# A change to a kernel

A Trainium2 kernel in raw Bass. Each change is traced through the code before it is run; then its result is given, and at the end why.

## The inputs

From the reference program:

~~~python
kernel_name = 'mk_flamingo_gated_d1_seqx_r4_1dc17b'
~~~

The reference program's inputs, by name, type and shape:

~~~text
x: float32 [4, 1024, 256]
ctx_1024: float32 [4, 77, 256]
g_xattn: float32 [1]
g_ffn: float32 [1]
L0_xattn_Wq: float32 [256, 256]
L0_xattn_bq: float32 [256]
L0_xattn_Wk: float32 [256, 256]
L0_xattn_bk: float32 [256]
L0_xattn_Wv: float32 [256, 256]
L0_xattn_bv: float32 [256]
L0_xattn_Wo: float32 [256, 256]
L0_xattn_bo: float32 [256]
L0_ffn_w_router: float32 [256, 8]
L0_ffn_w1: float32 [8, 256, 1024]
L0_ffn_b1: float32 [8, 1024]
L0_ffn_w2: float32 [8, 1024, 256]
L0_ffn_b2: float32 [8, 256]
~~~

## The kernel

This version passes the check below. Parts that the changes do not touch are left out, as marked.

~~~python
from contextlib import ExitStack
import concourse.bass as bass
from concourse import mybir
F32 = mybir.dt.float32
F16 = mybir.dt.float16
BF16 = mybir.dt.bfloat16
I32 = mybir.dt.int32
U32 = mybir.dt.uint32
ALU = mybir.AluOpType
ACT = mybir.ActivationFunctionType
AX = mybir.AxisListType
P = 128
BATCH, SEQ, D = 4, 1024, 256
KEYS = 77
HEADS = 16
DH = D // HEADS
E = 8
HID = 1024
TOKENS = BATCH * SEQ
LN_EPS = 1e-5
KC = D // P
HC = HID // P
PAIR = 2 * P
PAIRS = TOKENS // PAIR
PAIRS_PER_BATCH = SEQ // PAIR
TILES = TOKENS // P
BAND = 2 * DH
BANDS = P // BAND
SCORES = HEADS * KEYS
QUAD = 4 * KEYS
PCH = -(-SCORES // P)
VW = DH + 1
# ... lines 33 to 41 stand in the diff
MAX_TILES = TOKENS * 2 // SLOTS + E - 1
EARLY_TILES = 4
EARLY_PAIRS = 10
LATE_TILES = MAX_TILES - EARLY_TILES
assert EARLY_PAIRS * 4 * 128 > (EARLY_TILES - 1) * SLOTS + E * (SLOTS - 1)
FULL_TILES = MAX_TILES - 2 * (E - 1)
RUNS = 2 * E
REGION = TOKENS + SLOTS
# ... lines 50 to 80 stand in the diff
        return
    eng.wait_ge(sem, value)
def settled(eng, sem, item, per=1, part=None):
    ready(eng, sem, item, per, part)
    eng.nop(nofuse=True)
# ... lines 86 to 92 stand in the diff
    return 0 <= i < TILES
def pipeline(even, odd, first=-2):
    for j in range(first, PAIRS):
        even(j)
        odd(j)
def setup_phase(nc, t, k):
    banks = k.banks
    with ExitStack() as ctx:
        def sb(name, shape, dt=F32):
# ... lines 102 to 108 stand in the diff
        ctx_t = sb("ctx_t", [P, KC, BATCH * KEYS])
        key_hi, key_lo = (sb(n, [P, KC, BATCH * KEYS], F16) for n in ("key_hi", "key_lo"))
        bias_rows = sb("bias_rows", [E * HC + 3 * KC, P])
        head_mask = sb("head_mask", [P, P // DH], F16)
        odd_head = sb("odd_head", [P, 2])
        iota_i = sb("iota_i", [P, E], I32)
# ... lines 115 to 154 stand in the diff
                              t["L0_ffn_b1"].rearrange("e (m p) -> (e m) p", p=P)).then_inc(ld_bias, 16)
                for i, b in enumerate(("bq", "bk")):
                    act.dma_start(bias_rows[n_bias + KC * i:n_bias + KC * (i + 1), :].rearrange(
                        "c (r q) -> c r q", q=BAND),
                        t["L0_xattn_" + b].rearrange("(r c q) -> c r q", c=KC, q=BAND)).then_inc(ld_bias, 16)
# ... lines 160 to 162 left out
                for c in range(KC):
                    act.activation(ctx_t[:, c], banks[:, c, 0:BATCH * KEYS], ACT.Copy).then_inc(ctx_sb, 1)
                act.wait_ge(bias_done, 1)
                act.activation(k.bias_t[:], banks[:, 2, 0:n_bias + 3 * KC], ACT.Copy).then_inc(bias_sb, 1)
                act.wait_ge(bias_sb, 1)
                for c in range(KC):
# ... lines 169 to 183 stand in the diff
                pool.memset(k.ones[:], 1.0).then_inc(made, 1)
                pool.memset(head_mask[:], 1.0).then_inc(made, 1)
                pool.wait_ge(made, 3)
                pool.affine_select(out=k.ident[:], in_=k.ident[:], compare_op=ALU.not_equal, fill=1.0, base=0,
                                   pattern=[[-1, P]], channel_multiplier=1).then_inc(made, 1)
                pool.affine_select(out=k.before[:], in_=k.ones[:], compare_op=ALU.is_gt, fill=0.0, base=0,
                                   pattern=[[1, P]], channel_multiplier=-1).then_inc(made, 1)
                pool.affine_select(out=head_mask[:], in_=head_mask[:], compare_op=ALU.is_ge, fill=0.0, base=0,
                                   pattern=[[-DH, P // DH]], channel_multiplier=1).then_inc(made, 1)
# ... lines 193 to 196 left out
                pool.wait_ge(made, 6)
                pool.affine_select(out=head_mask[:], in_=head_mask[:], compare_op=ALU.is_ge, fill=0.0, base=DH - 1,
                                   pattern=[[DH, P // DH]], channel_multiplier=-1).then_inc(made, 1)
                pool.iota(iota_i[:], pattern=[[1, E]], base=0, channel_multiplier=0).then_inc(made, 1)
                pool.iota(iota_j[:], pattern=[[1, MAX_TILES + 1]], base=0, channel_multiplier=0).then_inc(made, 1)
                pool.iota(k.token_no[:], pattern=[[P, TOKENS // P]], base=0, channel_multiplier=1).then_inc(made, 1)
                pool.memset(k.minus_half[:], -0.5).then_inc(made, 1)
                pool.memset(k.seen[:], 0.0).then_inc(made, 1)
                pool.memset(k.pad_rows[:], 0.0).then_inc(made, 1)
                pool.wait_ge(made, 13)
                pool.iota(k.pad_rows[:, :, ROW - 1:ROW].bitcast(I32), pattern=[[P, SB], [1, 1]], base=TOKENS,
                          channel_multiplier=1).then_inc(made, 1)
                pool.wait_ge(made, 14)
                pool.tensor_copy(k.ident_bf[:], k.ident[:]).then_inc(made, 1)
# ... lines 211 to 223 stand in the diff
                pool.wait_ge(top_made, 2)
                pool.affine_select(out=k.spread_top[0:HEADS], in_=k.spread_top[0:HEADS], compare_op=ALU.is_ge, fill=0.0,
                                   base=0, pattern=[[1, PCH * P]], channel_multiplier=-KEYS).then_inc(top_made, 1)
                pool.wait_ge(top_made, 3)
                pool.affine_select(out=k.spread_top[0:HEADS], in_=k.spread_top[0:HEADS], compare_op=ALU.is_ge, fill=0.0,
                                   base=KEYS - 1, pattern=[[-1, PCH * P]], channel_multiplier=KEYS).then_inc(top_made, 1)
# ... lines 230 to 299 stand in the diff
                pe.wait_ge(ld_ctx, 16)
                for c in range(KC):
                    for b in range(BATCH):
# ... lines 303 to 352 stand in the diff
def tile_exists(tile):
    return not isinstance(tile, int) or 0 <= tile < MAX_TILES
def tile_pipeline(eng, step, first):
    for s in range(first, LOOP_TILES.start):
# ... lines 357 to 361 left out
        step(s // 2, s % 2)
def main_phase(nc, t, k, out, routed):
    S, T, V = k.banks[:, 0:4], k.banks[:, 4:7], k.banks[:, 7]
# ... lines 365 to 371 stand in the diff
    H = k.banks[:, 4:8]
    X_T = NORM
    Y = [PROJ, TURN]
    x_rows = t["x"].rearrange("b s d -> (b s) d").rearrange("(j t p) d -> j p t d", t=2, p=P)
    out_rows = out[0:TOKENS, :].rearrange("(j t p) d -> j p t d", t=2, p=P)
    with ExitStack() as ctx:
        def sb(name, shape, dt=F32):
            return ctx.enter_context(nc.sbuf_tensor(name, shape, dt))
        def sem(name):
            return ctx.enter_context(nc.semaphore(name))
        x_in, prob, row, pos, scat, x_in_ld = k.x_in, k.prob, k.row, k.pos, k.scat, k.x_in_ld
        q_hi, q_lo, x_norm, xn_t = k.q_hi, k.q_lo, k.x_norm, k.xn_t
        stats, mv, var_eps, rstd, neg_mean = k.stats, k.mv, k.var_eps, k.rstd, k.neg_mean
        top, top_t = k.top, k.top_t
        x_res = sb("x_res", [P, 2, 2, D])
        attn_t = sb("attn_t", [P, KC, PAIR])
# ... lines 388 to 394 stand in the diff
        best = sb("best", [P, 2, E])
        best_i = sb("best_i", [P, 2, E], U32)
        l_shift = sb("l_shift", [P, 2, E])
# ... lines 398 to 429 left out
        y = prob_t[:].rearrange("p c n -> p (c n)")[:, 0:2 * SB * D].rearrange("p (i b d) -> p i b d", i=2, b=SB)
        b2_b = k.arena[:, 0:E * D].rearrange("p (e d) -> p e d", e=E)
        meta = sb("meta", [P, 2, SB, E + 1])
        place = sb("place", [P, 2, E])
# ... lines 434 to 440 stand in the diff
            sem(n) for n in ("score_ps", "top_ps", "x2t_ps", "pt_ps", "av_ps", "logit_ps", "ot_ps", "wo_ps", "rank_ps"))
        top_t_sb, x2t_sb, pt_sb, prob_abs, ot_sb, router_exp, w_hi, norm2 = (
            sem(n) for n in ("top_t_sb", "x2t_sb", "pt_sb", "prob_abs", "ot_sb", "router_exp", "w_hi", "norm2"))
        top_sb, den_sb, attn_sb, x2_sb, stats2, router, places = (
            sem(n) for n in ("top_sb", "den_sb", "attn_sb", "x2_sb", "stats2", "router", "places"))
        factors2, res_bo, row_sb, w_lo = (sem(n) for n in ("factors2", "res_bo", "row_sb", "w_lo"))
        ROUTER_OPS = 12
        PLACE_OPS = 5
        count_ps, plan_consts, plan, early_plan = (sem(n) for n in ("count_ps", "plan_consts", "plan", "early_plan"))
        PLAN_OPS = 21
        EARLY_OPS = 15
        b2_ld = sem("b2_ld")
        x_row, row_ld = k.x_row, k.row_ld
        added = [sem(f"added{i}") for i in range(2)]
        xt_done, x_hi_sb, x_lo_sb = sem("xt_done"), sem("x_hi_sb"), sem("x_lo_sb")
        hid_ps, hid_sb, h_hi_sb, h_lo_sb = (sem(n) for n in ("hid_ps", "hid_sb", "h_hi_sb", "h_lo_sb"))
        y_ps, y_bias, y_sb, meta_sb = (sem(n) for n in ("y_ps", "y_bias", "y_sb", "meta_sb"))
        def expert(eng, tile):
            if isinstance(tile, int) and tile < EARLY_TILES:
                eng.wait_ge(early_plan, EARLY_OPS)
            elif isinstance(tile, int) and tile == EARLY_TILES:
                eng.wait_ge(plan, PLAN_OPS)
# ... lines 463 to 465 left out
        with nc.Block() as block:
            @block.sync
            def _(sp):
                def even(j):
# ... lines 470 to 488 stand in the diff
                        ready(sp, x2_st[(j - 1) % 2], (j - 1) // 2 - 1, 16)
                        sp.dma_start(x_res[:, (j - 1) % 2], x_rows[j - 1]).then_inc(x_res_ld[(j - 1) % 2], 16)
                def load_tile(j, pj):
                    ready(sp, xt_done, j - 2)
                    ready(sp, meta_sb, j - 2)
                    load_rows(sp, k, routed, j, pj)
                def step(m, par):
                    j, mj, pj = item(m, par, 2)
                    if isinstance(j, int) and j == FULL_TILES_LOADED:
                        sp.wait_ge(k.pads, 16 * (E + 1))
                    if tile_exists(j):
                        load_tile(j, pj)
                    if isinstance(j, int) and j == EARLY_TILES:
                        for e in range(E):
# ... lines 503 to 509 stand in the diff
                for i in range(ROWS_HELD):
                    sp.wait_ge(scat[i], 64 * len(range(i, EARLY_PAIRS, ROWS_HELD)))
                load_rows(sp, k, routed, 0, 0)
                even(PAIRS)
                odd(PAIRS)
                sp.wait_ge(score_ps, 4 * TILES)
# ... lines 516 to 520 left out
                sp.wait_ge(wo_ps, PAIRS)
# ... lines 522 to 610 left out
                    pool.wait_ge(added[i], 16 * SB * ((MAX_TILES + 1 - i) // 2))
            @block.scalar
            def _(act):
# ... lines 614 to 623 stand in the diff
                    act.activation(top_t[:], MAX_T, ACT.Copy).then_inc(top_t_sb, 1)
                def exponentials(i):
                    ready(act, av_ps, i - 1)
                    for g, (first, n) in enumerate(CHUNK_GROUPS):
                        ready(act, pt_ps, i, 3, g + 1)
                        act.activation(prob_t[:, first:first + n, :].rearrange("p c n -> p (c n)"), T[:, g, 0:n * P],
                                       ACT.Exp, scale=DH ** -0.5).then_inc(pt_sb, 1)
                def copy_normalised(j):
                    ready(act, xt_ps, j)
                    ready(act, q_ps, j - 1)
                    act.activation(xn_t[:].rearrange("p c n -> p (c n)"), NORM, ACT.Copy).then_inc(xt_sb, 1)
# ... lines 635 to 668 left out
                def high_rows(j):
# ... lines 670 to 672 left out
                    act.activation(x_hi.rearrange("p c n -> p (c n)"), X_T, ACT.Copy).then_inc(x_hi_sb, 1)
# ... lines 674 to 682 left out
                def even(j):
                    i = 2 * j
# ... lines 685 to 691 stand in the diff
                        copy_top(i - 1)
                    if follows(j + 1):
                        ready(act, q_ps, j + 1)
                        ready(act, score_ps, i - 1, 4)
                        for c in range(KC):
                            act.activation(q_hi[:, (j + 1) % 2, c], PROJ[:, c * PAIR:(c + 1) * PAIR], ACT.Identity,
                                           bias=k.bias_t[:, n_bias + c:n_bias + c + 1]).then_inc(q_sb, 1)
# ... lines 699 to 702 left out
                    if token_tile(i - 1):
                        exponentials(i - 1)
                def odd(j):
# ... lines 706 to 714 stand in the diff
                    if exists(j):
                        high_half(j, 1)
                    if exists(j + 2):
                        copy_normalised(j + 2)
# ... lines 719 to 1075 left out
            def _(pe):
# ... lines 1077 to 1092 left out
                def scores(i):
# ... lines 1094 to 1096 left out
                    for c in range(KC):
                        for n, (rows, keys) in enumerate(((q_hi, k.keys_hi), (q_hi, k.keys_lo), (q_lo, k.keys_hi))):
                            for r in range(BANDS):
                                band = slice(r * BAND, (r + 1) * BAND)
                                mm = pe.matmul(S[:, r, c * 2 * KEYS:(c + 1) * 2 * KEYS],
                                               rows[band, j % 2, c, tile * P:(tile + 1) * P],
                                               keys[band, b, c].rearrange("p a n -> p (a n)"),
# ... lines 1104 to 1115 stand in the diff
                            ready(pe, prob_abs, i)
                        for c in range(n):
                            pe.matmul(T[:, g, c * P:(c + 1) * P], prob[:, i % 2, (first + c) * P:(first + c + 1) * P],
                                      k.ident[:], is_transpose=True, start=(c == 0), stop=False, skip_group_check=True)
                        if g == 0:
                            ready(pe, top_t_sb, i)
                        for c in range(n):
                            mm = pe.matmul(T[:, g, c * P:(c + 1) * P], k.spread_top[:, (first + c) * P:(first + c + 1) * P],
                                           top_t[:], start=False, stop=(c == n - 1), skip_group_check=True)
                        mm.then_inc(pt_ps, 1)
# ... lines 1126 to 1132 stand in the diff
                        for c in range(start, start + size):
                            first, n = chunk_heads(c)
                            mm = pe.matmul(V[:, first * VW:(first + n) * VW], prob_t[:, c, :], k.v_rows[:, b, c, 0:n * VW],
                                           start=(c == 0), stop=(c == PCH - 1), skip_group_check=True)
                    mm.then_inc(av_ps, 1)
                def turn_pair(dst, src, done):
                    for c in range(KC):
                        for tile in range(2):
                            mm = pe.transpose(dst[:, c * PAIR + tile * P:c * PAIR + (tile + 1) * P],
                                              src[:, tile, c * P:(c + 1) * P], k.ident[:])
                    mm.then_inc(done, 1)
                def turn_normalised(j):
                    ready(pe, norm1, j, 2)
                    ready(pe, xt_sb, j - 1)
                    turn_pair(NORM, x_norm, xt_ps)
# ... lines 1148 to 1159 left out
                def turn_rows(j):
                    ready(pe, norm2, j, 2)
                    ready(pe, ot_sb, min(j + 1, PAIRS - 1), KC)
                    turn_pair(TURN, row[:, j % ROWS_HELD, :, 0:D], x2t_ps)
# ... lines 1164 to 1228 left out
                            second_layer(j, e, pj, b)
                def even(j):
                    i = 2 * j
# ... lines 1232 to 1244 stand in the diff
                        ready(pe, xt_sb, j + 1)
                        for o in range(KC):
                            for c in range(KC):
                                mm = pe.matmul(PROJ[:, o * PAIR:(o + 1) * PAIR], k.wq_t[:, c, o * P:(o + 1) * P],
                                               xn_t[:, c], start=(c == 0), stop=(c == KC - 1))
                        mm.then_inc(q_ps, 1)
                    if exists(j - 2):
                        turn_attention(j - 2)
                    if token_tile(i - 1):
                        turn_probs(i - 1)
                def odd(j):
                    i = 2 * j + 1
# ... lines 1257 to 1262 stand in the diff
                        turn_top(i - 1)
                    ready(pe, prob_abs, min(i, TILES - 1))
                    if exists(j - 3):
                        turn_rows(j - 3)
# ... lines 1267 to 1309 left out
def load_rows(sp, k, routed, tile, par):
    at = sp.value_load(k.row_of[0:1, bass.ds(tile, 1)], min_val=0, max_val=E * REGION)
    sp.dma_start(k.x_row[:, par], routed[bass.ds(at, SLOTS), :].rearrange("(t p) r -> p t r", p=P))\
        .then_inc(k.row_ld[par], 16)
def gated_cross_attention_and_experts(nc, t, out):
    k = Kept()
    with ExitStack() as ctx:
        def sb(name, shape, dt=F32):
            return ctx.enter_context(nc.sbuf_tensor(name, shape, dt))
        k.banks = ctx.enter_context(nc.psum_tensor("banks", [P, 8, 512], F32))
        k.w1_hi, k.w1_lo = (sb(n, [P, E, KC, HID], F16) for n in ("w1_hi", "w1_lo"))
        k.w2_hi, k.w2_lo = (sb(n, [P, E, HC, D], F16) for n in ("w2_hi", "w2_lo"))
        k.ident = sb("ident", [P, P])
        k.ones = sb("ones", [P, P], BF16)
        k.before = sb("before", [P, P], BF16)
        k.bias_t = sb("bias_t", [P, E * HC + 3 * KC])
        k.gates = sb("gates", [P, 2])
        k.expert_no = sb("expert_no", [P, E])
        k.tile_no = sb("tile_no", [P, MAX_TILES + 1])
        k.region_of = sb("region_of", [P, E])
        k.seen = sb("seen", [P, E], BF16)
        k.pad_rows = sb("pad_rows", [P, SB, ROW])
        k.row = sb("row", [P, ROWS_HELD, 2, ROW])
# ... lines 1333 to 1335 left out
        k.row_of = sb("row_of", [P, MAX_TILES + 1], I32)
        k.x_row = sb("x_row", [P, 2, SB, ROW])
        k.row_ld = [ctx.enter_context(nc.semaphore(f"row_ld{i}")) for i in range(2)]
# ... lines 1339 to 1345 stand in the diff
                return attn_ctx.enter_context(nc.sbuf_tensor(name, shape, dt))
            k.wq_t, k.wo_t = (k.x_row[:, i].rearrange("p b r -> p (b r)")[:, 0:KC * D].rearrange(
                "p (c n) -> p c n", c=KC) for i in range(2))
            k.arena = sba("arena", [P, 2 * KC * PAIR + 2 * BATCH * KC * KEYS])
            lent = k.arena[:].bitcast(F16)
            k.keys_hi, k.keys_lo = (
                lent[:, i * BATCH * KC * 2 * KEYS:(i + 1) * BATCH * KC * 2 * KEYS].rearrange(
                    "p (b c i k) -> p b c i k", b=BATCH, c=KC, i=2) for i in range(2))
# ... lines 1354 to 1359 stand in the diff
            k.spread_top = sba("spread_top", [P, PCH * P], BF16)
            k.v_area = sba("v_area", [P, HC * SLOTS])
            k.v_rows = k.v_area[:, 0:BATCH * PCH * VCOLS].rearrange("p (b c n) -> p b c n", b=BATCH, c=PCH)
# ... lines 1363 to 1375 left out
            k.stats1, k.factors1, k.norm1, k.xt_ps, k.xt_sb, k.q_ps, k.q_sb, k.q_lo_sb = (
                attn_ctx.enter_context(nc.semaphore(n))
# ... lines 1378 to 1398 left out
~~~

## The check

Each version is built for the chip and then run in the instruction-level simulator with its race detector on. The run must end, and the outputs must be finite and agree with the reference within bounds. A version can fail by a data race, a semaphore race, a deadlock, NaN or inf, wrong values, a read of memory that it has not written, or a refusal by the build. The simulator fills memory that was never written with NaN and refuses most reads of bytes that still belong to an earlier tile.

## Change 1, to the kernel above

~~~diff
--- before.py
+++ after.py
@@ -33,9 +33,10 @@
 CHUNK_GROUPS = ((0, 4), (4, 4), (8, PCH - 8))
 FACTOR_OPS = (3, 4)
 ROWS_HELD = 3
-POOL_PIECES = 4
-EARLY_PIECES = 13
-LATE_PIECES = 17
+SHIFTS = KEYS + 2 * P
+CHUNK_BANKS = ((4, (1, 3)), (5, (4, 6)), (6, (7, 0, 2)), (7, (5, 8, 9)))
+HEAD_PAIRS = 2
+HALF_LAYER = KC * HID // 2
 VCOLS = 3 * VW
 SLOTS = 256
 SB = SLOTS // P
@@ -50,31 +51,17 @@
 ROUTED = E * REGION + SLOTS
 ROW = D + E + 1
 W_SCALE = 64.0
+LENDING = slice(E - 3, E)
 def chunk_heads(c):
     first = P * c // KEYS
     return first, min((P * c + P - 1) // KEYS, HEADS - 1) - first + 1
 def chunk_rows(c):
     return min(P, SCORES - P * c)
-def value_pieces():
-    pieces = []
-    for h in range(HEADS):
-        row = h * KEYS
-        while row < (h + 1) * KEYS:
-            c = row // P
-            n = min((c + 1) * P, (h + 1) * KEYS) - row
-            pieces.append((h, c, row - h * KEYS, row - c * P, n))
-            row += n
-    return pieces
-def values_with_ones(k):
-    return k.prob[0:KEYS, 1, 0:BATCH * HEADS * VW].rearrange("k (b h w) -> k b h w", b=BATCH, h=HEADS)
-def place_values(eng, k, pieces, placed):
-    for h, c, key, part, n in pieces:
-        col = (h - chunk_heads(c)[0]) * VW
-        eng.dma_start(k.v_rows[part:part + n, :, c, col:col + VW],
-                      values_with_ones(k)[key:key + n, :, h, :]).then_inc(placed, 16)
-def values_placed(eng, k):
-    eng.wait_ge(k.v_placed[0], 16 * (len(value_pieces()) - POOL_PIECES))
-    eng.wait_ge(k.v_placed[1], 16 * POOL_PIECES)
+def load_stage(sp, t, k, j, half):
+    w = (t["L0_ffn_w1"], t["L0_ffn_w2"])[j % 2][j // 2]
+    rows = w.shape[0] // 2
+    sp.dma_start(k.stage[:, half].rearrange("p (c n) -> p c n", n=w.shape[1]),
+                 w[half * rows:(half + 1) * rows].rearrange("(c p) n -> p c n", p=P)).then_inc(k.stage_ld[half], 16)
 def ready(eng, sem, item, per=1, part=None):
     value = item * per + (per if part is None else part)
     if isinstance(value, int) and value <= 0:
@@ -86,7 +73,7 @@
 def exists(pair):
     return 0 <= pair < PAIRS
 def follows(pair):
-    return 0 < pair < PAIRS
+    return HEAD_PAIRS <= pair < PAIRS
 def item(m, par, shift):
     return 2 * m + (par + shift), m + (par + shift) // 2, (par + shift) % 2
 def token_tile(i):
@@ -102,7 +89,7 @@
             return ctx.enter_context(nc.sbuf_tensor(name, shape, dt))
         def sem(name):
             return ctx.enter_context(nc.semaphore(name))
-        lent = k.w1_lo[:].rearrange("p e c n -> p (e c n)").bitcast(F32)
+        lent = k.w1_lo[:, LENDING].rearrange("p e c n -> p (e c n)").bitcast(F32)
         w_raw = lent[:, 0:4 * KC * D].rearrange("p (w c d) -> p w c d", w=4, c=KC)
         wk_t, wv_t = (lent[:, i * KC * D:(i + 1) * KC * D].rearrange("p (c d) -> p c d", c=KC) for i in (4, 5))
         ctx_raw = sb("ctx_raw", [KEYS, BATCH, D])
@@ -115,40 +102,45 @@
         iota_j = sb("iota_j", [P, MAX_TILES + 1], I32)
         bo_b = sb("bo_b", [P, D])
         g_b = sb("g_b", [P, 2])
-        v_aug = values_with_ones(k)
         x_rows = t["x"].rearrange("b s d -> (b s) d").rearrange("(j t p) d -> j p t d", t=2, p=P)
+        x_norm = (k.x_norm, k.x_norm_1)
+        xn_t = (k.xn_t, k.xn_t_1)
+        WK, WV, WQ, WO = 4, 5, 6, 0
+        XT, QT = (3, 7), (2, 6)
         ld_w = [sem(f"ld_w{i}") for i in range(4)]
         ld_ctx, ld_bias, ld_g, ld_bo, ld_wr = (
             sem(n) for n in ("ld_ctx", "ld_bias", "ld_g", "ld_bo", "ld_wr"))
         made = sem("made")
         consts = sem("consts")
         wt_done = sem("wt_done")
-        wt_sb = sem("wt_sb")
+        wk_sb, wq_sb, wv_sb, wo_sb = (sem(n) for n in ("wk_sb", "wq_sb", "wv_sb", "wo_sb"))
         ctx_done, ctx_sb = sem("ctx_done"), sem("ctx_sb")
         bias_done, bias_sb = sem("bias_done"), sem("bias_sb")
         key_done, key_sb = sem("key_done"), sem("key_sb")
-        v_done, v_sb = sem("v_done"), sem("v_sb")
+        v_done = sem("v_done")
         tanh_sb = sem("tanh_sb")
         spread, key_lo_sb = sem("spread"), sem("key_lo_sb")
-        top_made, top_copied = sem("top_made"), sem("top_copied")
+        top_made = sem("top_made")
         n_bias = E * HC
-        weights = ["Wk", "Wv", "Wq", "Wo"]
-        turned = [wk_t, wv_t, k.wq_t, k.wo_t]
-        def spread_keys(dve, half, out, c):
-            for i in range(2):
-                dve.tensor_scalar(out[:, :, c, i], half[:, c].rearrange("p (b k) -> p b k", k=KEYS),
-                                  odd_head[:, i:i + 1], None, ALU.mult).then_inc(spread, 1)
         with nc.Block() as block:
             @block.sync
             def _(sp):
+                def load_weight(i, name):
+                    sp.dma_start(w_raw[:, i], t["L0_xattn_" + name].rearrange("(c p) i -> p c i", p=P))\
+                        .then_inc(ld_w[i], 16)
+                def load_rows(j):
+                    sp.dma_start(k.x_in[:, j % 2], x_rows[j]).then_inc(k.x_in_ld[j % 2], 16)
                 sp.dma_start(ctx_raw[:], t["ctx_1024"].rearrange("b k d -> k b d")).then_inc(ld_ctx, 16)
-                for i, w in enumerate(weights):
-                    sp.dma_start(w_raw[:, i], t["L0_xattn_" + w].rearrange("(c p) i -> p c i", p=P)).then_inc(ld_w[i], 16)
-                for j in range(2):
-                    sp.dma_start(k.x_in[:, j], x_rows[j]).then_inc(k.x_in_ld[j], 16)
-                sp.wait_ge(consts, 2)
-                sp.wait_ge(v_sb, BATCH // 2)
-                place_values(sp, k, value_pieces()[POOL_PIECES:EARLY_PIECES], k.v_placed[0])
+                load_weight(0, "Wk")
+                load_rows(0)
+                load_weight(1, "Wq")
+                load_rows(1)
+                load_weight(2, "Wv")
+                load_weight(3, "Wo")
+                load_stage(sp, t, k, 0, 0)
+                load_stage(sp, t, k, 0, 1)
+                sp.wait_ge(k.norm1, 2)
+                load_rows(2)
             @block.scalar
             def _(act):
                 act.dma_start(bias_rows[0:n_bias, :],
@@ -169,15 +161,34 @@
                     act.wait_ge(key_done, c + 1)
                     act.activation(key_hi[:, c], banks[:, c, 0:BATCH * KEYS], ACT.Identity,
                                    bias=k.bias_t[:, n_bias + KC + c:n_bias + KC + c + 1]).then_inc(key_sb, 1)
+                act.wait_ge(wt_done, 2)
+                for c in range(KC):
+                    act.activation(
+                        k.wq_t[:, c].rearrange("p (o r q) -> p o r q", o=KC, q=BAND),
+                        banks[:, WQ, c * D:(c + 1) * D].rearrange("p (r o q) -> p o r q", o=KC, q=BAND),
+                        ACT.Copy).then_inc(wq_sb, 1)
+                act.wait_ge(k.xt_ps, 1)
+                act.activation(xn_t[0][:].rearrange("p c n -> p (c n)"), banks[:, XT[0]], ACT.Copy).then_inc(k.xt_sb, 1)
+                act.wait_ge(wt_done, 3)
+                act.activation(wv_t.rearrange("p c o -> p (c o)"), banks[:, WV], ACT.Copy).then_inc(wv_sb, 1)
+                act.wait_ge(k.xt_ps, 2)
+                act.activation(xn_t[1].rearrange("p c n -> p (c n)"), banks[:, XT[1]], ACT.Copy).then_inc(k.xt_sb, 1)
                 act.wait_ge(ld_g, 32)
                 act.activation(k.gates[:], g_b[:], ACT.Tanh).then_inc(tanh_sb, 1)
+                for j in range(HEAD_PAIRS):
+                    act.wait_ge(k.q_ps, j + 1)
+                    for c in range(KC):
+                        act.activation(k.q_hi[:, j, c], banks[:, QT[j], c * PAIR:(c + 1) * PAIR], ACT.Identity,
+                                       bias=k.bias_t[:, n_bias + c:n_bias + c + 1]).then_inc(k.q_sb, 1)
+                act.wait_ge(consts, 1)
+                for half in range(2):
+                    act.wait_ge(v_done, half + 1)
+                    act.activation(k.v_aug[:, :, 2 * half:2 * half + 2, 0:DH].rearrange("k h b d -> k b h d"),
+                                   banks[0:KEYS, (WK, WV)[half]].rearrange("k (b h d) -> k b h d", b=2, d=DH),
+                                   ACT.Copy).then_inc(k.v_sb, 1)
+                act.wait_ge(wt_done, 4)
+                act.activation(k.wo_t[:].rearrange("p c o -> p (c o)"), banks[:, WO], ACT.Copy).then_inc(wo_sb, 1)
                 act.wait_ge(ld_wr, 16)
-                act.wait_ge(k.xt_ps, 1)
-                act.activation(k.xn_t[:].rearrange("p c n -> p (c n)"), banks[:, 3], ACT.Copy).then_inc(k.xt_sb, 1)
-                act.wait_ge(k.q_ps, 1)
-                for c in range(KC):
-                    act.activation(k.q_hi[:, 0, c], banks[:, 2, c * PAIR:(c + 1) * PAIR], ACT.Identity,
-                                   bias=k.bias_t[:, n_bias + c:n_bias + c + 1]).then_inc(k.q_sb, 1)
             @block.gpsimd
             def _(pool):
                 pool.memset(k.ident[:], 0.0).then_inc(made, 1)
@@ -211,13 +222,23 @@
                 pool.memset(k.top[:], 0.0).then_inc(made, 1)
                 pool.memset(k.top_t[:], 0.0).then_inc(made, 1)
                 pool.memset(k.prob[:, :, SCORES:PCH * P], 0.0).then_inc(made, 1)
-                pool.wait_ge(k.stats1, 4)
-                pool.tensor_scalar(k.var_eps[:, 0], k.mv[:, 0, :, 1:2], LN_EPS, None, ALU.add).then_inc(k.factors1, 1)
-                pool.tensor_scalar(k.neg_mean[:, 0], k.mv[:, 0, :, 0:1], -1.0, None, ALU.mult).then_inc(k.factors1, 1)
-                pool.wait_ge(k.factors1, 1)
-                pool.tensor_tensor(k.rstd[:, 0], k.var_eps[:, 0],
-                                   k.minus_half[:].unsqueeze(2).to_broadcast([P, 2, 1]), ALU.pow)\
-                    .then_inc(k.factors1, 1)
+                pool.memset(k.shift, 0.0).then_inc(k.shift_made, 1)
+                pool.wait_ge(k.shift_made, 1)
+                pool.affine_select(out=k.shift, in_=k.shift, compare_op=ALU.not_equal, fill=1.0, base=P,
+                                   pattern=[[-1, SHIFTS]], channel_multiplier=1).then_inc(k.shift_made, 1)
+                for j in range(HEAD_PAIRS):
+                    pool.wait_ge(k.stats1, 4 * (j + 1))
+                    pool.tensor_scalar(k.var_eps[:, j], k.mv[:, j, :, 1:2], LN_EPS, None, ALU.add).then_inc(k.factors1, 1)
+                    pool.tensor_scalar(k.neg_mean[:, j], k.mv[:, j, :, 0:1], -1.0, None, ALU.mult).then_inc(k.factors1, 1)
+                    pool.wait_ge(k.factors1, FACTOR_OPS[0] * j + 1)
+                    pool.tensor_tensor(k.rstd[:, j], k.var_eps[:, j],
+                                       k.minus_half[:].unsqueeze(2).to_broadcast([P, 2, 1]), ALU.pow)\
+                        .then_inc(k.factors1, 1)
+                pool.wait_ge(k.factors1, FACTOR_OPS[0] * HEAD_PAIRS)
+                pool.wait_ge(k.norm1, 2)
+                for tile in range(2):
+                    pool.tensor_scalar(x_norm[1][:, tile], k.x_in[:, 1, tile], k.neg_mean[:, 1, tile, 0:1],
+                                       k.rstd[:, 1, tile, 0:1], ALU.add, ALU.mult).then_inc(k.norm1, 1)
                 pool.memset(k.spread_top[:], 0.0).then_inc(top_made, 1)
                 pool.wait_ge(top_made, 1)
                 pool.memset(k.spread_top[0:HEADS], -1.0).then_inc(top_made, 1)
@@ -230,70 +251,62 @@
                 pool.wait_ge(top_made, 4)
                 for part in range(1, 3):
                     pool.dma_start(k.spread_top[part * HEADS:(part + 1) * HEADS], k.spread_top[0:HEADS])\
-                        .then_inc(top_copied, 16)
-                pool.wait_ge(consts, 2)
-                pool.wait_ge(v_sb, BATCH // 2)
-                place_values(pool, k, value_pieces()[0:POOL_PIECES], k.v_placed[1])
-                pool.wait_ge(top_copied, 32)
+                        .then_inc(k.top_copied, 16)
             @block.vector
             def _(dve):
-                dve.memset(k.v_rows, 0.0).then_inc(consts, 1)
-                dve.memset(v_aug, 1.0).then_inc(consts, 1)
-                dve.wait_ge(made, 9)
-                dve.tensor_copy(k.expert_no[:], iota_i[:]).then_inc(consts, 1)
-                dve.tensor_copy(k.tile_no[:], iota_j[:]).then_inc(consts, 1)
-                dve.wait_ge(consts, 4)
-                dve.tensor_scalar(k.region_of[:], k.expert_no[:], float(REGION), None, ALU.mult).then_inc(consts, 1)
-                dve.tensor_reduce(odd_head[:], head_mask[:].rearrange("p (h i) -> p i h", i=2), AX.X, ALU.add)\
-                    .then_inc(consts, 1)
-                def copy_turned(i):
-                    dve.wait_ge(wt_done, i + 1)
-                    if i % 2:
-                        dve.tensor_copy(turned[i][:].rearrange("p c o -> p (c o)"), banks[:, 4 + i, :]).then_inc(wt_sb, 1)
-                        return
-                    for c in range(KC):
-                        copy = dve.tensor_copy(
-                            turned[i][:, c].rearrange("p (o r q) -> p o r q", o=KC, q=BAND),
-                            banks[:, 4 + i, c * D:(c + 1) * D].rearrange("p (r o q) -> p o r q", o=KC, q=BAND))
-                    copy.then_inc(wt_sb, 1)
+                dve.memset(k.v_aug[:, :, :, DH:VW], 1.0).then_inc(consts, 1)
+                def spread_keys(half, out, c):
+                    for i in range(2):
+                        dve.tensor_scalar(out[:, :, c, i], half[:, c].rearrange("p (b k) -> p b k", k=KEYS),
+                                          odd_head[:, i:i + 1], None, ALU.mult).then_inc(spread, 1)
                 def key_low_half(c):
                     dve.wait_ge(key_sb, c + 1)
                     dve.scalar_tensor_tensor(key_lo[:, c], banks[:, c, 0:BATCH * KEYS],
                                              k.bias_t[:, n_bias + KC + c:n_bias + KC + c + 1], key_hi[:, c],
                                              ALU.add, ALU.subtract).then_inc(key_lo_sb, 1)
-                for i in range(2):
-                    copy_turned(i)
-                dve.wait_ge(k.x_in_ld[0], 16)
-                for tile in range(2):
-                    dve.bn_stats(k.stats[:, 0, tile], k.x_in[:, 0, tile]).then_inc(k.stats1, 1)
-                dve.wait_ge(k.stats1, 2)
-                for tile in range(2):
-                    dve.bn_aggr(k.mv[:, 0, tile], k.stats[:, 0, tile]).then_inc(k.stats1, 1)
+                def row_statistics(j):
+                    dve.wait_ge(k.x_in_ld[j], 16)
+                    for tile in range(2):
+                        dve.bn_stats(k.stats[:, j, tile], k.x_in[:, j, tile]).then_inc(k.stats1, 1)
+                    dve.wait_ge(k.stats1, 4 * j + 2)
+                    for tile in range(2):
+                        dve.bn_aggr(k.mv[:, j, tile], k.stats[:, j, tile]).then_inc(k.stats1, 1)
+                dve.wait_ge(made, 9)
+                dve.tensor_copy(k.expert_no[:], iota_i[:]).then_inc(consts, 1)
+                dve.tensor_copy(k.tile_no[:], iota_j[:]).then_inc(consts, 1)
+                dve.wait_ge(consts, 3)
+                dve.tensor_scalar(k.region_of[:], k.expert_no[:], float(REGION), None, ALU.mult).then_inc(consts, 1)
+                dve.tensor_reduce(odd_head[:], head_mask[:].rearrange("p (h i) -> p i h", i=2), AX.X, ALU.add)\
+                    .then_inc(consts, 1)
+                dve.wait_ge(wt_done, 1)
+                for c in range(KC):
+                    dve.tensor_copy(
+                        wk_t[:, c].rearrange("p (o r q) -> p o r q", o=KC, q=BAND),
+                        banks[:, WK, c * D:(c + 1) * D].rearrange("p (r o q) -> p o r q", o=KC, q=BAND))\
+                        .then_inc(wk_sb, 1)
+                for j in range(HEAD_PAIRS):
+                    row_statistics(j)
                 key_low_half(0)
-                dve.wait_ge(consts, 6)
-                spread_keys(dve, key_hi, k.keys_hi, 0)
+                dve.wait_ge(consts, 5)
+                spread_keys(key_hi, k.keys_hi, 0)
                 dve.wait_ge(k.factors1, 3)
                 for tile in range(2):
-                    dve.tensor_scalar(k.x_norm[:, tile], k.x_in[:, 0, tile], k.mv[:, 0, tile, 0:1],
+                    dve.tensor_scalar(x_norm[0][:, tile], k.x_in[:, 0, tile], k.mv[:, 0, tile, 0:1],
                                       k.rstd[:, 0, tile, 0:1], ALU.subtract, ALU.mult).then_inc(k.norm1, 1)
                 key_low_half(1)
-                copy_turned(2)
                 dve.wait_ge(key_lo_sb, KC)
-                spread_keys(dve, key_hi, k.keys_hi, 1)
-                for pair in range(BATCH // 2):
-                    dve.wait_ge(v_done, pair + 1)
-                    dve.tensor_copy(v_aug[:, 2 * pair:2 * pair + 2, :, 0:DH].rearrange("k b h d -> k (b h) d"),
-                                    banks[0:KEYS, 4 + pair, :].rearrange("k (a d) -> k a d", d=DH)).then_inc(v_sb, 1)
-                    spread_keys(dve, key_lo, k.keys_lo, pair)
-                copy_turned(3)
-                dve.wait_ge(k.q_sb, KC)
+                spread_keys(key_hi, k.keys_hi, 1)
                 for c in range(KC):
-                    dve.scalar_tensor_tensor(k.q_lo[:, 0, c], banks[:, 2, c * PAIR:(c + 1) * PAIR],
-                                             k.bias_t[:, n_bias + c:n_bias + c + 1], k.q_hi[:, 0, c],
-                                             ALU.add, ALU.subtract).then_inc(k.q_lo_sb, 1)
+                    spread_keys(key_lo, k.keys_lo, c)
                 dve.wait_ge(tanh_sb, 1)
                 dve.wait_ge(ld_bo, 16)
                 dve.tensor_scalar(k.gated_bo[:], bo_b[:], k.gates[:, 0:1], None, ALU.mult).then_inc(consts, 1)
+                for j in range(HEAD_PAIRS):
+                    dve.wait_ge(k.q_sb, KC * (j + 1))
+                    for c in range(KC):
+                        dve.scalar_tensor_tensor(k.q_lo[:, j, c], banks[:, QT[j], c * PAIR:(c + 1) * PAIR],
+                                                 k.bias_t[:, n_bias + c:n_bias + c + 1], k.q_hi[:, j, c],
+                                                 ALU.add, ALU.subtract).then_inc(k.q_lo_sb, 1)
             @block.tensor
             def _(pe):
                 pe.wait_ge(made, 4)
@@ -303,50 +316,57 @@
                         mm = pe.transpose(banks[:, c, b * KEYS:(b + 1) * KEYS], ctx_raw[:, b, c * P:(c + 1) * P],
                                           k.ident[0:KEYS, 0:KEYS])
                 mm.then_inc(ctx_done, 1)
-                def turn_weight(i):
+                def turn_weight(i, bank):
                     pe.wait_ge(ld_w[i], 16)
                     for c in range(KC):
                         for o in range(KC):
-                            mm = pe.transpose(banks[:, 4 + i, c * D + o * P:c * D + (o + 1) * P],
+                            mm = pe.transpose(banks[:, bank, c * D + o * P:c * D + (o + 1) * P],
                                               w_raw[:, i, o, c * P:(c + 1) * P], k.ident[:])
                     mm.then_inc(wt_done, 1)
-                for i in range(2):
-                    turn_weight(i)
+                def turn_rows(j):
+                    pe.wait_ge(k.norm1, 2 * (j + 1))
+                    for c in range(KC):
+                        for tile in range(2):
+                            mm = pe.transpose(banks[:, XT[j], c * PAIR + tile * P:c * PAIR + (tile + 1) * P],
+                                              x_norm[j][:, tile, c * P:(c + 1) * P], k.ident[:])
+                    mm.then_inc(k.xt_ps, 1)
+                def project_queries(j):
+                    pe.wait_ge(k.xt_sb, j + 1)
+                    for o in range(KC):
+                        for c in range(KC):
+                            mm = pe.matmul(banks[:, QT[j], o * PAIR:(o + 1) * PAIR], k.wq_t[:, c, o * P:(o + 1) * P],
+                                           xn_t[j][:, c], start=(c == 0), stop=(c == KC - 1))
+                    mm.then_inc(k.q_ps, 1)
+                turn_weight(0, WK)
                 pe.wait_ge(ld_bias, 64)
                 pe.transpose(banks[:, 2, 0:n_bias + 3 * KC], bias_rows[:],
                              k.ident[0:n_bias + 3 * KC, 0:n_bias + 3 * KC]).then_inc(bias_done, 1)
                 pe.wait_ge(ctx_sb, KC)
-                pe.wait_ge(wt_sb, 1)
+                pe.wait_ge(wk_sb, KC)
                 for o in range(KC):
                     for c in range(KC):
                         mm = pe.matmul(banks[:, o, 0:BATCH * KEYS], wk_t[:, c, o * P:(o + 1) * P], ctx_t[:, c],
                                        start=(c == 0), stop=(c == KC - 1))
                     mm.then_inc(key_done, 1)
-                turn_weight(2)
-                pe.wait_ge(k.norm1, 2)
-                for c in range(KC):
-                    for tile in range(2):
-                        mm = pe.transpose(banks[:, 3, c * PAIR + tile * P:c * PAIR + (tile + 1) * P],
-                                          k.x_norm[:, tile, c * P:(c + 1) * P], k.ident[:])
-                mm.then_inc(k.xt_ps, 1)
-                pe.wait_ge(wt_sb, 2)
-                for pair in range(BATCH // 2):
+                turn_weight(1, WQ)
+                turn_rows(0)
+                turn_weight(2, WV)
+                pe.wait_ge(wq_sb, KC)
+                pe.wait_ge(bias_sb, 1)
+                project_queries(0)
+                turn_rows(1)
+                project_queries(1)
+                pe.wait_ge(wv_sb, 1)
+                for half in range(2):
                     for j in range(2):
-                        b = 2 * pair + j
+                        b = 2 * half + j
                         for c in range(KC):
-                            mm = pe.matmul(banks[0:KEYS, 4 + pair, j * D:(j + 1) * D],
+                            mm = pe.matmul(banks[0:KEYS, (WK, WV)[half], j * D:(j + 1) * D],
                                            ctx_t[:, c, b * KEYS:(b + 1) * KEYS], wv_t[:, c],
                                            start=(c == 0), stop=(c == KC - 1))
                     mm.then_inc(v_done, 1)
-                turn_weight(3)
-                pe.wait_ge(k.xt_sb, 1)
-                pe.wait_ge(wt_sb, 3)
-                pe.wait_ge(bias_sb, 1)
-                for o in range(KC):
-                    for c in range(KC):
-                        mm = pe.matmul(banks[:, 2, o * PAIR:(o + 1) * PAIR], k.wq_t[:, c, o * P:(o + 1) * P],
-                                       k.xn_t[:, c], start=(c == 0), stop=(c == KC - 1))
-                mm.then_inc(k.q_ps, 1)
+                pe.wait_ge(key_lo_sb, 1)
+                turn_weight(3, WO)
 LOOP_TILES = range(6, MAX_TILES - 3 - (MAX_TILES - 3) % 2)
 FULL_TILES_LOADED = 7
 assert EARLY_TILES <= FULL_TILES_LOADED <= min(FULL_TILES, LOOP_TILES.start + 2)
@@ -365,7 +385,6 @@
     PROJ, TURN, NORM, ROUTE = (S[:, i] for i in range(4))
     MAX_T = T[:, 2, PAIR:PAIR + P // 2].bitcast(BF16)
     n_bias = E * HC
-    HALF_LAYER = KC * HID // 2
     NT = LATE_TILES + 1
     HID_BANKS = 4
     PER = HC // HID_BANKS
@@ -388,7 +407,7 @@
         x2_t = sb("x2_t", [P, KC, PAIR])
         prob_t = sb("prob_t", [P, PCH, P])
         attn = sb("attn", [P, 2, D])
-        stage = sb("stage", [P, 2, HALF_LAYER])
+        stage, stage_ld = k.stage, k.stage_ld
         den = sb("den", [P, 2, HEADS])
         offset = sb("offset", [P, 2, 1])
         logits = sb("logits", [P, 2, E])
@@ -434,7 +453,7 @@
         placed = sb("placed", [P, 2, 2, E])
         x_res_ld = [sem(f"x_res_ld{i}") for i in range(2)]
         x2_st = [sem(f"x2_st{i}") for i in range(2)]
-        stage_ld = [sem(f"stage_ld{i}") for i in range(2)]
+        chunk_ps, v_rows_sb = sem("chunk_ps"), sem("v_rows_sb")
         stats1, factors1, norm1, xt_ps, xt_sb, q_ps, q_sb, q_lo_sb = (
             k.stats1, k.factors1, k.norm1, k.xt_ps, k.xt_sb, k.q_ps, k.q_sb, k.q_lo_sb)
         score_ps, top_ps, x2t_ps, pt_ps, av_ps, logit_ps, ot_ps, wo_ps, rank_ps = (
@@ -470,19 +489,13 @@
                     if exists(j - 3):
                         ready(sp, x2_sb, j - 3)
                         sp.dma_start(out_rows[j - 3], x_res[:, (j - 3) % 2]).then_inc(x2_st[(j - 3) % 2], 16)
-                    if exists(j + 3) and j + 3 >= 2:
+                    if exists(j + 3) and j + 3 > HEAD_PAIRS:
                         ready(sp, norm1, j + 1, 2)
                         sp.dma_start(x_in[:, (j + 3) % 2], x_rows[j + 3]).then_inc(x_in_ld[(j + 3) % 2], 16)
-                    if exists(j):
-                        w = (t["L0_ffn_w1"], t["L0_ffn_w2"])[j % 2][j // 2]
-                        rows = w.shape[0] // 2
+                    if exists(j) and j > 0:
                         for half in range(2):
                             ready(sp, w_lo, j - 1, 2, half + 1)
-                            sp.dma_start(stage[:, half].rearrange("p (c n) -> p c n", n=w.shape[1]),
-                                         w[half * rows:(half + 1) * rows].rearrange("(c p) n -> p c n", p=P))\
-                                .then_inc(stage_ld[half], 16)
-                    if j == 0:
-                        place_values(sp, k, value_pieces()[LATE_PIECES:], k.v_placed[0])
+                            load_stage(sp, t, k, j, half)
                 def odd(j):
                     if exists(j - 1):
                         ready(sp, norm2, j - 3, 2)
@@ -503,7 +516,6 @@
                             at = sp.value_load(k.pad_at[0:1, e:e + 1], min_val=0, max_val=E * REGION - SLOTS)
                             sp.dma_start(routed[bass.ds(at, SLOTS), :].rearrange("(t p) r -> p t r", p=P),
                                          k.pad_rows[:]).then_inc(k.pads, 16)
-                place_values(sp, k, value_pieces()[EARLY_PIECES:LATE_PIECES], k.v_placed[0])
                 pipeline(even, odd)
                 sp.wait_ge(early_plan, EARLY_OPS)
                 sp.wait_ge(q_ps, PAIRS)
@@ -614,10 +626,19 @@
                 def absolute_scores(i):
                     ready(act, score_ps, i, 4)
                     ready(act, pt_ps, i - 2, 3)
-                    if i == 1:
-                        values_placed(act, k)
                     act.activation(prob[:, i % 2, 0:SCORES].rearrange("p (q n) -> p q n", q=4), S[:, :, 0:QUAD], ACT.Abs)\
                         .then_inc(prob_abs, 1)
+                def copy_chunks(turn):
+                    for n, (bank, chunks) in enumerate(CHUNK_BANKS[2 * turn:2 * turn + 2]):
+                        act.wait_ge(chunk_ps, 2 * turn + n + 1)
+                        at = 0
+                        for c in chunks:
+                            heads = chunk_heads(c)[1]
+                            act.activation(
+                                k.v_rows[:, :, c, 0:heads * VW].rearrange("p b (n w) -> p b n w", w=VW),
+                                k.banks[:, bank, at:at + heads * BATCH * VW].rearrange(
+                                    "p (n b w) -> p b n w", n=heads, w=VW), ACT.Copy).then_inc(v_rows_sb, 1)
+                            at += heads * BATCH * VW
                 def copy_top(i):
                     ready(act, top_ps, i)
                     ready(act, pt_ps, i - 1, 3)
@@ -685,7 +706,7 @@
                     if exists(j):
                         absolute_scores(i)
                     if j == 0:
-                        copy_normalised(1)
+                        copy_chunks(0)
                     if exists(j - 3):
                         normalise_row(j - 3)
                     if token_tile(i - 1):
@@ -706,9 +727,12 @@
                     i = 2 * j + 1
                     if exists(j):
                         absolute_scores(i)
+                    if j == 0:
+                        copy_chunks(1)
+                        copy_top(i - 1)
                     if exists(j):
                         high_half(j, 0)
-                    if token_tile(i - 1):
+                    if j > 0 and token_tile(i - 1):
                         copy_top(i - 1)
                     if exists(j - 3):
                         copy_rows(j - 3)
@@ -1104,12 +1128,31 @@
                                                start=(n == 0), stop=(n == 2))
                                 if c == KC - 1 and n == 2:
                                     mm.then_inc(score_ps, 1)
+                def place_values(turn):
+                    if turn == 0:
+                        pe.wait_ge(k.v_sb, BATCH // 2)
+                        pe.wait_ge(k.shift_made, 2)
+                    for bank, chunks in CHUNK_BANKS[2 * turn:2 * turn + 2]:
+                        at = 0
+                        for c in chunks:
+                            first, heads = chunk_heads(c)
+                            for h in range(first, first + heads):
+                                move = P + P * c - KEYS * h
+                                mm = pe.matmul(k.banks[:, bank, at:at + BATCH * VW], k.shift[:, move:move + P],
+                                               k.v_aug[:, h].rearrange("k b w -> k (b w)"), start=True, stop=True,
+                                               skip_group_check=True)
+                                at += BATCH * VW
+                        mm.then_inc(chunk_ps, 1)
                 def turn_top(i):
+                    if i == 0:
+                        pe.wait_ge(v_rows_sb, sum(len(chunks) for _, chunks in CHUNK_BANKS[0:3]))
                     ready(pe, top_sb, i, 3)
                     ready(pe, pt_sb, i - 1, 3)
                     pe.transpose(MAX_T, top[:, i % 2].bitcast(BF16).rearrange("p (h b) -> p h b", b=2)[:, :, 1],
                                  k.ident_bf[:]).then_inc(top_ps, 1)
                 def turn_probs(i):
+                    if i == 0:
+                        pe.wait_ge(k.top_copied, 32)
                     for g, (first, n) in enumerate(CHUNK_GROUPS):
                         ready(pe, pt_sb, i - 1, 3, g + 1)
                         if g == 0:
@@ -1126,7 +1169,7 @@
                 def values(i):
                     b = i // 2 // PAIRS_PER_BATCH
                     if i == 0:
-                        values_placed(pe, k)
+                        pe.wait_ge(v_rows_sb, PCH)
                     ready(pe, attn_sb, i - 1)
                     for g, (start, size) in enumerate(CHUNK_GROUPS):
                         ready(pe, pt_sb, i, 3, g + 1)
@@ -1232,13 +1275,13 @@
                     score_banks_free(i)
                     if exists(j):
                         scores(i)
+                    if j == 0:
+                        place_values(0)
                     if token_tile(i - 2):
                         values(i - 2)
                     if token_tile(i - 1):
                         turn_top(i - 1)
                     ready(pe, prob_abs, min(i, TILES - 1))
-                    if j == 0:
-                        turn_normalised(1)
                     if exists(j - 4):
                         ranks(j - 4)
                     if follows(j + 1):
@@ -1257,6 +1300,8 @@
                     score_banks_free(i)
                     if exists(j):
                         scores(i)
+                    if j == 0:
+                        place_values(1)
                     if token_tile(i - 2):
                         values(i - 2)
                     if token_tile(i - 1):
@@ -1339,7 +1384,10 @@
         k.pads = ctx.enter_context(nc.semaphore("pads"))
         k.scat = [ctx.enter_context(nc.semaphore(f"scat{i}")) for i in range(ROWS_HELD)]
         k.x_in_ld = [ctx.enter_context(nc.semaphore(f"x_in_ld{i}")) for i in range(2)]
-        k.v_placed = [ctx.enter_context(nc.semaphore(f"v_placed{i}")) for i in range(2)]
+        k.stage_ld = [ctx.enter_context(nc.semaphore(f"stage_ld{i}")) for i in range(2)]
+        k.v_sb, k.top_copied, k.shift_made = (
+            ctx.enter_context(nc.semaphore(n)) for n in ("v_sb", "top_copied", "shift_made"))
+        k.stage = sb("stage", [P, 2, HALF_LAYER])
         routed = nc.dram_tensor("routed", [ROUTED, ROW], F32, kind="Internal").ap()
         with ExitStack() as attn_ctx:
             def sba(name, shape, dt=F32):
@@ -1354,6 +1402,13 @@
             k.q_hi, k.q_lo = (
                 lent[:, 2 * BATCH * KC * 2 * KEYS + i * 2 * KC * PAIR:2 * BATCH * KC * 2 * KEYS + (i + 1) * 2 * KC * PAIR]
                 .rearrange("p (i c n) -> p i c n", i=2, c=KC) for i in range(2))
+            lent = k.w2_lo[:, LENDING].rearrange("p e c n -> p (e c n)").bitcast(F32)
+            n_aug = HEADS * BATCH * VW
+            k.v_aug = lent[0:KEYS, 0:n_aug].rearrange("k (h b w) -> k h b w", h=HEADS, b=BATCH)
+            k.shift = lent[0:KEYS, n_aug:n_aug + SHIFTS]
+            k.x_norm_1, k.xn_t_1 = (
+                lent[:, n_aug + SHIFTS + i * 2 * D:n_aug + SHIFTS + (i + 1) * 2 * D].rearrange("p (a n) -> p a n", a=2)
+                for i in range(2))
             k.ident_bf = sba("ident_bf", [P, P], BF16)
             k.top = sba("top", [P, 2, P])
             k.top_t = sba("top_t", [P, P], BF16)
~~~

### Trace

1. The hunks, in order.
- Constants: `SHIFTS`, `CHUNK_BANKS`, `HEAD_PAIRS`, `HALF_LAYER`; the piece constants go.
- Helpers: the DMA value placement goes; `load_stage` and `LENDING` arrive.
- `follows` now starts at pair 2.
- Setup: scratch moves to experts 5..7 of `w1_lo`; new bank names; weight semaphores split.
- Setup queues: SP loads weights, rows 0..2 and stage 0; ACT, Pool, DVE and PE also prepare pair 1 and build `v_aug` and `shift`.
- Main: `stage` comes from `k`; new `chunk_ps` and `v_rows_sb`; SP skips stage 0 and row pairs up to 2.
- Main ACT and PE: `copy_chunks` and `place_values` fill `v_rows` through banks 4..7; `top_copied` is waited on by PE; pair 1's turn and copy go.
- Allocation: `stage` moves outward; `v_aug`, `shift`, `x_norm_1`, `xn_t_1` lie in experts 5..7 of `w2_lo`.

2. Do the lent areas fit? `w1_lo[:, LENDING]` is 3*2*1024 F16, or 3072 F32 per partition; `w_raw` takes 2048 and `wk_t`, `wv_t` end at 6*512 = 3072. `w2_lo` also lends 3072: `n_aug` = 16*4*17 = 1088, plus 333 = 1421, plus two times 512 = 2445. Both fit. Expert weights load as `j // 2`, so expert 5 comes at j=10 and 11. `load_stage` for j waits on `w_lo` of j-1, and the lent data is last read at j=0.

3. Is the shift matrix right? `affine_select` fills 1 where 128 + k - m = 0, so m = k + 128. With `move = P + P*c - KEYS*h`, output row p takes k = p + 128c - 77h, which is the packed row.
- c=0, h=0: move 128, slice to 256. h=1: move 51.
- c=4, h=6: move 178; h=8: move 24.
- c=9: 1152//77 = 14, heads 14 and 15, moves 202 and 125.
The largest possible move is 204, ending at 332 of 333; the smallest is at least 1. Rows outside a head meet zero columns, so every output row is written, padding rows 80..127 of chunk 9 included.

4. Do the chunks fit a bank? Each head takes 4*17 = 68 columns. Head counts for c=0..9 are 2,3,2,3,3,2,3,3,2,2. Bank 4: 6 heads, 408. Bank 5: 6, 408. Bank 6: 3+2+2 = 7, 476. Bank 7: 6, 408. All are below 512, and all ten chunks appear. Each `start=True` clears bits but not data, per the Trainium skill's PSUM page, and each of these matmuls is a whole group, so earlier columns keep their values.

5. Was the removed `dve.memset(k.v_rows, 0.0)` needed? `values` reads `0:n*VW` with n from `chunk_heads`; `copy_chunks` writes the same `heads*VW` columns on all 128 partitions. No unwritten byte is read.

6. Who writes `v_aug` first? DVE sets column 16 and raises `consts` to 1; ACT waits `consts, 1`, writes columns 0..15 twice, and raises `v_sb` to 2; PE waits 2. `shift` is written by Pool and PE waits `shift_made` 2. The PSUM layout (b h d) agrees with the ACT view `k b h d`. F32 operands on 77 partitions serve both matmul inputs.

7. Setup banks on PE, walked in order: `turn_weight(0)` to 4; bias to 2; keys to 0 and 1 after `ctx_sb`; Wq to 6; rows 0 to 3; Wv to 5. `project_queries(0)` overwrites bank 2 after `bias_sb` 1. Rows 1 go to 7. `project_queries(1)` overwrites bank 6 after `wq_sb` 2. Values overwrite 4 (after `wk_sb` 2) and 5 (after `wv_sb` 1). Wo overwrites 0 after `key_lo_sb` 1, and DVE itself waited on ACT's `key_sb` 1. DVE reads banks 2 and 6 for `q_lo` only behind `q_sb` 2 and 4, after ACT's reads. No two engines share a bank unordered.

8. Can setup deadlock? ACT goes wq, xt_ps 1, wt_done 3, xt_ps 2, q_ps 1, q_ps 2, v_done, wt_done 4. PE's proj0 needs `xt_sb` 1, given before ACT waits for `xt_ps` 2; rows 1 needs `norm1` 4 from Pool, which needs `stats1` 8 and `norm1` 2. DVE does both statistics before key work and normalises pair 0 at `factors1` 3. DVE's late waits on `tanh_sb` and `q_sb` hold nothing PE needs: `key_lo_sb` comes earlier. No cycle.

9. Shared counters. Pool waits `norm1, 2` before its two increments, so the wait for 2 has only DVE as source. `factors1` rises only from Pool: 3 then 6; for j=1 the wait is 4, var_eps of pair 1. `stats1` rises only from DVE: wait 2, then 6. SP issues row pair 2 into `x_in[:, 0]` only after `norm1` 2, when every pair-0 reader has finished, so `x_in_ld[0]` 16 still means pair 0. Pool's read of `x_in[:, 1]` follows DVE's wait through `stats1` 8.

10. Counters handed to the main phase. At j=-1 SP skips pair 2 since 2 > 2 is false; at j=0 it loads pair 3 after `norm1` 4. `copy_normalised(2)` needs `xt_ps` 3 and `q_ps` 2; setup left 2 and 2, and `turn_normalised(2)` supplies the third. ACT's q copy starts at j=1 with pair 2, matching PE. `stage_ld` stands at 16 per half and j=1 adds the next. DVE's and Pool's main lines are left out; their use of `follows` is not judged.

11. Main j=0, banks 4..7. PE: scores(0), banks 4 and 5, scores(1), banks 6 and 7, then `turn_top(0)`, which writes bank 6 and waits `v_rows_sb` 2+2+3 = 7. ACT's order is abs(0), chunks of 4 and 5, abs(1), chunks of 6 and 7, then `copy_top(0)`. ACT's chunk copies need `chunk_ps` up to 4, given before PE waits. Is bank 7 overwritten early? `values(0)` waits `v_rows_sb` 10. Banks 4 and 5 are reused by `turn_probs(0)`, behind the 7. This closes.

12. The removed `pool.wait_ge(top_copied, 32)`: the two DMAs raise `k.top_copied` to 32 and PE waits for 32 in `turn_probs(0)`, before the first printed read of `spread_top`. The full total covers both transfers, as the Trainium skill's DMA page asks.

13. Space: `stage`, 8 KiB, was already live in main and is now live in setup too, where `prob_t`, `x_res` and others are absent. Main's own total does not grow.

14. No printed line yields a fault. The riskiest access is PE's reuse of bank 6 for `MAX_T` after the value chunks; the wait for `v_rows_sb` 7 closes it. The remaining doubt is in the left-out DVE and Pool lines that rely on `follows`. A pass is the forecast.

Verdict before the run: it passes the check (chance of passing: 82 in 100).

### Result

The version passed the check. It also gave the right result on a Trainium2 chip.

## Why change 1 passed

A near version failed with a data race:

~~~text
PsumBankConflict: PSUM bank conflict (core 0): Activation READ(banks) and the earlier PE WRITE(banks) both use PSUM bank 4, partitions 0-31, and nothing orders them: the earlier instruction is PE instruction #83 and engine Activation is only synchronized with PE instructions through #80.
Prior Instruction I-5454 :  PE Matmult out=[dt.float32@banks_set+2388:[[4096, 128], [1, 68]]] in=[dt.float32@w2_lo_set+5528:[[8192, 77], [1, 68]], dt.float32@w2_lo_set+6258:[[8192, 77], [1, 128]]] start_tensor_calc=True stop_tensor_calc=True tile_size=(128, 128) tile_position=(0, 0)  update:S[chunk_ps]++1
[cut]
~~~

From that version to this one:

~~~diff
--- before.py
+++ after.py
@@ -630,11 +630,9 @@
                         .then_inc(prob_abs, 1)
                 def copy_chunks(turn):
-                    n = sum(len(chunks) for _, chunks in CHUNK_BANKS[:2 * turn])
-                    for bank, chunks in CHUNK_BANKS[2 * turn:2 * turn + 2]:
+                    for n, (bank, chunks) in enumerate(CHUNK_BANKS[2 * turn:2 * turn + 2]):
+                        act.wait_ge(chunk_ps, 2 * turn + n + 1)
                         at = 0
                         for c in chunks:
                             heads = chunk_heads(c)[1]
-                            n += 1
-                            act.wait_ge(chunk_ps, n)
                             act.activation(
                                 k.v_rows[:, :, c, 0:heads * VW].rearrange("p b (n w) -> p b n w", w=VW),
@@ -1145,6 +1143,8 @@
                                                skip_group_check=True)
                                 at += BATCH * VW
-                            mm.then_inc(chunk_ps, 1)
+                        mm.then_inc(chunk_ps, 1)
                 def turn_top(i):
+                    if i == 0:
+                        pe.wait_ge(v_rows_sb, sum(len(chunks) for _, chunks in CHUNK_BANKS[0:3]))
                     ready(pe, top_sb, i, 3)
                     ready(pe, pt_sb, i - 1, 3)
@@ -1153,5 +1153,4 @@
                 def turn_probs(i):
                     if i == 0:
-                        pe.wait_ge(v_rows_sb, PCH)
                         pe.wait_ge(k.top_copied, 32)
                     for g, (first, n) in enumerate(CHUNK_GROUPS):
~~~

The easiest place to break is the sharing of one bank by two or three chunks: PE writes chunk after chunk into a bank that ACT then copies out. The printed code raises `mm.then_inc(chunk_ps, 1)` once per bank, after the loop over `chunks`, and ACT runs `act.wait_ge(chunk_ps, 2 * turn + n + 1)` before its first read of that bank. So ACT reads bank 4 only when chunks 1 and 3 are both written.

The near version raised `chunk_ps` and waited per chunk. Its message fits: the output offset 2388 is 2048 + 340, so bank 4, and 340 = 5*68, the sixth head slot, the last of chunk 3. ACT was synchronized through #80; #83 is three matmuls later, as chunk 3's three heads are after chunk 1's three. Likely ACT was copying chunk 1.

The PSUM page states the rule: different engines on one bank and quadrant collide even at disjoint columns. Reuse of the banks is held by `pe.wait_ge(v_rows_sb, sum(len(chunks) for _, chunks in CHUNK_BANKS[0:3]))` in `turn_top`, 2 + 2 + 3 = 7 copies, and for bank 7 by the wait for `PCH` in `values`. The near version lacks the `turn_top` wait; its printed message stops at bank 4, so what that absence alone would do is not run.

The trace in hindsight. Step 11 carries the forecast: its counts, 2 + 2 + 3 = 7 and `chunk_ps` 4, recount correctly, as do step 4's columns 408, 408, 476 and 408. It closes the later reuse of banks 4 to 7. It does not ask whether ACT could read one chunk while PE still writes another in the same bank, the fault the near version shows; the position of the increment and the wait is never quoted. The outcome is right with that gap.

Step 10 set aside the left-out DVE and Pool lines that use `follows`, and step 14 kept that doubt. The passed check settles it for this version, and the chip run gave the right result.

To carry over. When several pieces of work are packed into one PSUM bank for another engine to copy out, check that the completion count and the wait cover the whole bank before the first read, and that the bank's next writer waits for all the copies.
